# Indirect gather of routed expert rows into the `picked` ring, and its combine into the residual

A Trainium2 kernel in raw Bass, reviewed for correctness before it was run.

## The reference

~~~python
import numpy as np
import jax
import jax.numpy as jnp
def _softmax(x, axis=-1):
    return jax.nn.softmax(x, axis=axis)
def _gelu(x):
    return jax.nn.gelu(x, approximate=True)
def _silu(x):
    return jax.nn.silu(x)
def _sigmoid(x):
    return jax.nn.sigmoid(x)
def _layernorm(x, axis=-1, eps=1e-05):
    m = jnp.mean(x, axis=axis, keepdims=True)
    v = jnp.var(x, axis=axis, keepdims=True)
    return (x - m) / jnp.sqrt(v + eps)
def _scatter_add(tgt, idx, src, axis=0):
    return tgt.at[idx].add(src)
def _segment_sum(src, seg, n):
    return jax.ops.segment_sum(src, seg, n)
kernel_name = 'mk_prb_d1_jaxref_r8_edf36e'
def setup_inputs(seed: int=0):
    np.random.seed(seed)
    _w = jnp.asarray
    def _L0_attn_setup():
        import jax, jax.numpy as jnp
        import numpy as np
        import math
        NUM_HEADS = 16
        def rotate_half(x):
            x1 = x[..., ::2]
            x2 = x[..., 1::2]
            return jnp.concatenate([-x2, x1], axis=-1)
        def rope_sin_cos(T, D):
            inv_freq = 1.0 / 10000.0 ** (jnp.arange(0, D, 2, dtype=jnp.float32) / D)
            pos = jnp.arange(T, dtype=jnp.float32)
            freqs = pos[:, None] * inv_freq[None, :]
            emb = jnp.concatenate([freqs, freqs], axis=-1)
            return (jnp.sin(emb)[None, None, :, :], jnp.cos(emb)[None, None, :, :])
        key = jax.random.key(seed)
        k1, k2, k3, k4, k5 = jax.random.split(key, 5)
        B, T, C = (2, 256, 128)
        s = 1.0 / math.sqrt(C)
        return {'x': jax.random.normal(k1, (B, T, C), dtype=jnp.float32), 'Wqkv': jax.random.normal(k2, (C, 3 * C), dtype=jnp.float32) * s, 'bqkv': jnp.zeros((3 * C,), dtype=jnp.float32), 'Wout': jax.random.normal(k3, (C, C), dtype=jnp.float32) * s, 'bout': jnp.zeros((C,), dtype=jnp.float32)}
    _L0_attn_in = _L0_attn_setup()
    def _L0_ffn_setup():
        import jax, jax.numpy as jnp
        import numpy as np
        B, S, D = (2, 256, 128)
        I = 64
        E = 16
        TOP_K = 2
        def _mlp(x, wg, wu, wd):
            return jnp.einsum('bsi,id->bsd', jax.nn.silu(x @ wg) * (x @ wu), wd)
        key = jax.random.key(seed)
        ks = jax.random.split(key, 10)
        sc_d = 1.0 / np.sqrt(D)
        sc_i = 1.0 / np.sqrt(I)
        return {'x': jax.random.normal(ks[0], (B, S, D), dtype=jnp.float32), 'gate_w': jax.random.normal(ks[1], (D, E), dtype=jnp.float32) * sc_d, 'gate_b': jnp.zeros((E,), dtype=jnp.float32), 'shared_wg': jax.random.normal(ks[2], (D, I), dtype=jnp.float32) * sc_d, 'shared_wu': jax.random.normal(ks[3], (D, I), dtype=jnp.float32) * sc_d, 'shared_wd': jax.random.normal(ks[4], (I, D), dtype=jnp.float32) * sc_i, 'experts_wg': jax.random.normal(ks[5], (E, D, I), dtype=jnp.float32) * sc_d, 'experts_wu': jax.random.normal(ks[6], (E, D, I), dtype=jnp.float32) * sc_d, 'experts_wd': jax.random.normal(ks[7], (E, I, D), dtype=jnp.float32) * sc_i}
    _L0_ffn_in = _L0_ffn_setup()
    _d = {'L0_attn_x': _L0_attn_in['x'], 'L0_attn_Wqkv': _L0_attn_in['Wqkv'], 'L0_attn_bqkv': _L0_attn_in['bqkv'], 'L0_attn_Wout': _L0_attn_in['Wout'], 'L0_attn_bout': _L0_attn_in['bout'], 'L0_ffn_gate_w': _L0_ffn_in['gate_w'], 'L0_ffn_gate_b': _L0_ffn_in['gate_b'], 'L0_ffn_shared_wg': _L0_ffn_in['shared_wg'], 'L0_ffn_shared_wu': _L0_ffn_in['shared_wu'], 'L0_ffn_shared_wd': _L0_ffn_in['shared_wd'], 'L0_ffn_experts_wg': _L0_ffn_in['experts_wg'], 'L0_ffn_experts_wu': _L0_ffn_in['experts_wu'], 'L0_ffn_experts_wd': _L0_ffn_in['experts_wd']}
    _x0 = _d['L0_attn_x']
    _d['L0_attn_x'] = jax.random.normal(jax.random.fold_in(jax.random.key(seed), 1), (8, 256, 128), dtype=_x0.dtype)
    del _x0
    return _d
def reference(L0_attn_x, L0_attn_Wqkv, L0_attn_bqkv, L0_attn_Wout, L0_attn_bout, L0_ffn_gate_w, L0_ffn_gate_b, L0_ffn_shared_wg, L0_ffn_shared_wu, L0_ffn_shared_wd, L0_ffn_experts_wg, L0_ffn_experts_wu, L0_ffn_experts_wd):
    def _L0_attn_ref(x, Wqkv, bqkv, Wout, bout):
        import jax, jax.numpy as jnp
        import numpy as np
        import math
        NUM_HEADS = 16
        def rotate_half(x):
            x1 = x[..., ::2]
            x2 = x[..., 1::2]
            return jnp.concatenate([-x2, x1], axis=-1)
        def rope_sin_cos(T, D):
            inv_freq = 1.0 / 10000.0 ** (jnp.arange(0, D, 2, dtype=jnp.float32) / D)
            pos = jnp.arange(T, dtype=jnp.float32)
            freqs = pos[:, None] * inv_freq[None, :]
            emb = jnp.concatenate([freqs, freqs], axis=-1)
            return (jnp.sin(emb)[None, None, :, :], jnp.cos(emb)[None, None, :, :])
        B, T, C = x.shape
        H = NUM_HEADS
        D = C // H
        qkv = x @ Wqkv + bqkv
        qkv = qkv.reshape(B, T, 3, H, D).transpose(2, 0, 3, 1, 4)
        q, k, v = (qkv[0], qkv[1], qkv[2])
        sin, cos = rope_sin_cos(T, D)
        q = q * cos + rotate_half(q) * sin
        k = k * cos + rotate_half(k) * sin
        scores = jnp.einsum('bhtd,bhsd->bhts', q, k) / math.sqrt(D)
        probs = jax.nn.softmax(scores, axis=-1)
        attn = jnp.einsum('bhts,bhsd->bhtd', probs, v)
        attn = attn.transpose(0, 2, 1, 3).reshape(B, T, C)
        return attn @ Wout + bout
    def _L0_ffn_ref(x, gate_w, gate_b, shared_wg, shared_wu, shared_wd, experts_wg, experts_wu, experts_wd):
        import jax, jax.numpy as jnp
        import numpy as np
        B, S, D = (2, 256, 128)
        I = 64
        E = 16
        TOP_K = 2
        def _mlp(x, wg, wu, wd):
            return jnp.einsum('bsi,id->bsd', jax.nn.silu(x @ wg) * (x @ wu), wd)
        router_logits = jax.nn.sigmoid(x @ gate_w + gate_b)
        expert_values, expert_indices = jax.lax.top_k(router_logits, k=TOP_K)
        expert_values = expert_values / jnp.sum(expert_values, axis=-1, keepdims=True)
        hg = jnp.einsum('bsd,edi->bsei', x, experts_wg)
        hu = jnp.einsum('bsd,edi->bsei', x, experts_wu)
        all_outputs = jnp.einsum('bsei,eid->bsed', jax.nn.silu(hg) * hu, experts_wd)
        selected = jnp.take_along_axis(all_outputs, expert_indices[..., None], axis=2)
        expert_weighted = jnp.sum(expert_values[..., None] * selected, axis=2)
        return x + _mlp(x, shared_wg, shared_wu, shared_wd) + expert_weighted
    x = L0_attn_x
    xn = _layernorm(x, axis=-1)
    x = x + _L0_attn_ref(xn, L0_attn_Wqkv, L0_attn_bqkv, L0_attn_Wout, L0_attn_bout) + _L0_ffn_ref(xn, L0_ffn_gate_w, L0_ffn_gate_b, L0_ffn_shared_wg, L0_ffn_shared_wu, L0_ffn_shared_wd, L0_ffn_experts_wg, L0_ffn_experts_wu, L0_ffn_experts_wd)
    return x
_drawn_inputs = setup_inputs
def setup_inputs(seed=0):
    import zlib
    import numpy as np
    out = dict(_drawn_inputs(seed))
    spreads = {'L0_attn_bqkv': (0.0, 0.1), 'L0_attn_bout': (0.0, 0.1), 'L0_ffn_gate_b': (0.0, 0.1)}
    factors = {}
    for name, (base, spread) in spreads.items():
        noise = np.random.default_rng([zlib.crc32(name.encode()), seed]).standard_normal(out[name].shape)
        drawn = base * np.exp(spread * noise) if base else spread * noise
        out[name] = jnp.asarray(drawn.astype(out[name].dtype))
    for name, factor in factors.items():
        out[name] = (out[name] * factor).astype(out[name].dtype)
    return out
~~~

## The kernel before

This version passed the check below.

Parts that the change does not touch are left out, as marked.

~~~python
import numpy as np
import concourse.bass as bass
from concourse import mybir
from contextlib import ExitStack
B, T, C, H, D = 8, 256, 128, 16, 8
E, I, TOPK = 16, 64, 2
P = 128
GB = 2
G = B // GB
GT = GB * T
NTB = GT // P
NT = G * NTB
SB = T // P
NQ = 4
QB = H // NQ
NBLK = B * QB
LEAD = 4
NX = E + 1
PRODUCTS = ((0, 0), (1, 0), (2, 0), (0, 1), (1, 1), (0, 2))
RUNS = (((0, 3, 0), (3, 2, 0), (5, 1, 0)), ((0, 3, 0), (3, 2, 1), (5, 1, 2)))
WRITES = sum(len(runs) for runs in RUNS)
TERMS = len(PRODUCTS)
PARTS = 3
KROWS = TERMS * D
MROW = 2 * KROWS
MROWS = 2 * PARTS
KALL = MROW + MROWS
SCALE = float(D) ** -0.5
EPS = 1e-5
QT = 4
QUADS = 12
TILES = QT * QUADS
SLOTS = TILES * P
ALLQ = G + QUADS
RING = 3
OUTS = 3
FIRST, LAST = -LEAD, NBLK + 1
FIRST_SHARED, FIRST_SPARSE = 0, 10
XRING = 6
PICKS = 8
SPLIT_STAGES = 5
PART_STAGES = (1, 3, 4)
SPLIT_BLOCK = {
# ... lines 44 to 47 left out
RESIDUAL_BLOCK = {-1: 0, 0: 1, 1: 2, 2: 3}
SCRATCH_BLOCK = {2: -1, 3: 1, 4: 3, 5: 11, 6: 16, 7: 19}
ROUTE_STAGES = 12
ROUTE_STEP = -12
PLACE_STAGES = 7
PLACE_STEP = 1
SORTED_LEAD, STORED_LAG = 6, 9
SCATTER_BLOCK = 2
SCATTERS = 5
GATHER_BLOCK = 21
GATHERS = 2
GATHER_TILES = tuple(range(NT - NTB, NT)) + tuple(range(NT - NTB))
# ... lines 60 to 94 left out
PROLOGUE = (("X", 0), ("Q0", 0), ("Q1", 0), ("K0", 0), ("K1", 0), ("X", 1), ("X", 2), ("X", 3), ("GATE", 0),
            ("V", 0))
EPILOGUE = (("T2", B - 1), ("O1", B - 1))
PLAN = plan()
# ... lines 99 to 126 left out
def layer_kernel(nc, x, wqk, wv, bias, wout, bout, gate_w, gate_b, wgu, wd,
                 cos, sin, ident, identb, iota, steps128, earlier, before, tileno, kones, out):
    f32, bf16, u32, i32 = mybir.dt.float32, mybir.dt.bfloat16, mybir.dt.uint32, mybir.dt.int32
    ALU = mybir.AluOpType
    ACT = mybir.ActivationFunctionType
    AX = mybir.AxisListType
    S_USE, F_USE = score_uses(), ring_uses()
    q_dram = nc.dram_tensor("q_parts", [B, 4, NQ, KROWS, T], bf16).ap()
    k_dram = nc.dram_tensor("k_parts", [B, 4, NQ, KROWS, T], bf16).ap()
    xs_dram = nc.dram_tensor("x_sorted", [SLOTS, C], f32).ap()
    ys_dram = nc.dram_tensor("y_sorted", [SLOTS, C], f32).ap()
    ctx = ExitStack()
    with ctx:
        def sb(name, shape, dt=f32):
            return ctx.enter_context(nc.sbuf_tensor(name, shape, dt))
        def ps(name):
            return ctx.enter_context(nc.psum_tensor(name, [P, 512], f32))
        def sem(name):
            return ctx.enter_context(nc.semaphore(name))
# ... lines 146 to 200 left out
        placed = sb("placed", [P, NT, TOPK, E])
        slot_of = sb("slot_of", [P, NT, TOPK], u32)
        xs = sb("xs", [P, XRING, QT, C])
        xsT = sb("xsT", [P, 2, QT * P])
# ... lines 205 to 207 left out
        ys = sb("ys", [P, OUTS, QT, C])
        picked = sb("picked", [P, PICKS, TOPK, C])
        S1 = [ps("S1a"), ps("S1b")]
        S2 = [ps("S2a"), ps("S2b")]
        PV, F = ps("PV"), [ps("Fa"), ps("Fb"), ps("Fc")]
# ... lines 213 to 232 left out
        ys_done = [sem(f"ys_done{k}") for k in range(OUTS)]
        gathered = [sem(f"gathered{k}") for k in range(PICKS)]
        out_done = sem("out_done")
        dve_step, pool_step = sem("dve_step"), sem("pool_step")
# ... lines 237 to 243 left out
        def split_stage(engine, queue, stage, w, g, slot):
            cols = slice(slot * T, (slot + 1) * T)
            whole, left, part = rope[:, w, 0, cols], rest[:, w, cols], [parts[:, w, k, cols] for k in range(PARTS)]
            if stage == 0:
                return engine.tensor_tensor(whole, whole, rope[:, w, 1, cols], ALU.add)
            if stage == 1:
                if g:
# ... lines 251 to 625 left out
        def _(dve):
# ... lines 627 to 641 left out
            def variances(gs):
# ... lines 643 to 647 left out
                nc.vector.tensor_scalar(veps[:, gs[0]:gs[-1] + 1], mv[:, gs[0]:gs[-1] + 1, :, 1], EPS, None,
                                        ALU.add).then_inc(stats_ready, 1)
            def inverse_std(gs, count):
                dve.wait_ge(std_ready, count)
                after(nc.vector.reciprocal(rstd[:, gs[0]:gs[-1] + 1], std[:, gs[0]:gs[-1] + 1]))
            def route(stage):
                if stage == 0:
                    emptied(dve, ("GATE", 0))
                    step(nc.vector.tensor_scalar(sig[:], sig[:], 1.0, None, ALU.add))
                elif stage == 1:
                    settled()
# ... lines 659 to 664 left out
                elif stage < 10:
# ... lines 666 to 668 left out
                    if stage == 6:
                        last = nc.vector.tensor_tensor(den2[:], top[:, :, 0:1], top[:, :, 1:2], ALU.add)
                    step(last)
                elif stage == 10:
# ... lines 673 to 679 left out
                elif stage == 11:
                    settled()
                    nc.vector.tensor_tensor(mask[:, 0:NT, :], hot[:, :, 0, :], hot[:, :, 1, :], ALU.add).then_inc(mask_ready, 1)
                    step(nc.vector.scalar_tensor_tensor(wk[:], top[:, :, 0:TOPK], 0.5,
                                                        den2[:].broadcast_to([P, NT, TOPK]), ALU.mult, ALU.mult))
            def place_rows(stage):
# ... lines 686 to 691 left out
                elif stage == 1:
                    settled()
                    step(nc.vector.tensor_reduce(ntile[:], over[:], axis=AX.X, op=ALU.add))
                elif stage == 2:
                    settled()
                    step(nc.vector.tensor_tensor(over[:], before_sb[:], ntile[:].unsqueeze(1).broadcast_to([P, E, E]),
                                                 ALU.mult))
                elif stage == 3:
                    settled()
                    step(nc.vector.tensor_reduce(base[:], over[:], axis=AX.X, op=ALU.add))
                elif stage == 4:
                    settled()
                    nc.vector.tensor_tensor(place[:], counts[:, 0:NT, :], base[:].unsqueeze(1).broadcast_to([P, NT, E]),
                                            ALU.add)
                    step(nc.vector.scalar_tensor_tensor(ends[:], ntile[:], float(P), base[:], ALU.mult, ALU.add))
                elif stage == 5:
                    settled()
                    after(nc.vector.tensor_tensor(
                        placed[:], hot[:], place[:].unsqueeze(2).broadcast_to([P, NT, TOPK, E]), ALU.mult))
                    after(nc.vector.tensor_reduce(topf[:], placed[:], axis=AX.X, op=ALU.add))
                    nc.vector.tensor_copy(slot_of[:], topf[:]).then_inc(slot_ready, 1)
                elif stage == 6:
                    settled()
                    after(nc.vector.tensor_tensor(
                        passed[:], ends[0:1].unsqueeze(1).broadcast_to([1, TILES, E]),
                        tileno_sb[:].unsqueeze(2).broadcast_to([1, TILES, E]), ALU.is_le))
                    after(nc.vector.tensor_reduce(owner[:], passed[:], axis=AX.X, op=ALU.add))
                    nc.vector.tensor_scalar(owner_at[:], owner[:], float(E - 1), float(P), ALU.min,
                                            ALU.mult).then_inc(owner_ready, 1)
            def maxima_to_rows(h):
                if h >= 2:
                    dve.wait_ge(max_ld[(h - 2) % 4], 16 * ((h - 2) // 4 + 1))
                use = S_USE["M", h]
                dve.wait_ge(s1_ready, use + 1)
                nc.vector.tensor_copy(mT[0:MROWS * NQ, h % 2, :],
                                      S1[use % 2].bitcast(bf16)[0:MROWS * NQ, 0:T]).then_inc(s1_read, 1)
            def combine(p):
                t, slot = GATHER_TILES[p], p % PICKS
                dve.wait_ge(gathered[slot], 16 * TOPK * (p // PICKS + 1))
                g, at = t // NTB, t % NTB
                emptied(dve, ("D", g))
                if g < G - 1:
                    emptied(dve, ("O1", GB * g + 1))
                for k in range(TOPK):
                    if k:
                        dve.wait_ge(picked_added, TOPK * p + k)
                    nc.vector.scalar_tensor_tensor(resid[:, g, at, :], picked[:, slot, k, :], wk[:, t, k:k + 1],
                                                   resid[:, g, at, :], ALU.mult, ALU.add).then_inc(picked_added, 1)
            def read(kind, n):
                key = (kind, n)
                bank, done = bank_of(key), f_read[F_USE[key] % RING]
                if kind in ("Q0", "Q1", "K0", "K1"):
                    w, half = "QK".index(kind[0]), int(kind[1])
                    if n == 0:
                        dve.wait_ge(ld_rope, 32)
                        dve.wait_ge(ld_bias, 16)
                    else:
                        dve.wait_ge(parts_done[1], PARTS * (2 * n - 1 + w))
                    filled(dve, key)
                    nc.vector.scalar_tensor_tensor(rope[:, w, half, :], bank[:], bias_sb[:, 2 * w + half:2 * w + half + 1],
                                                   (cos_sb, sin_sb)[half][:], ALU.add, ALU.mult).then_inc(done, 1)
                elif kind == "U":
                    both = bank[:].rearrange("p (t u i) -> p t u i", u=2, i=I)
                    dve.wait_ge(th_ready, n + 1)
                    nc.vector.scalar_tensor_tensor(th[:, n % 2], th[:, n % 2], 1.0, both[:, :, 0, :],
                                                   ALU.add, ALU.mult).then_inc(th_scaled, 1)
                    if n >= 2:
                        filled(dve, ("H", n - 2))
                    dve.wait_ge(th_scaled, n + 1)
                    nc.vector.tensor_tensor(hid[:, n % 2].rearrange("p (t i) -> p t i", i=I), th[:, n % 2],
                                            both[:, :, 1, :], ALU.mult).then_inc(done, 1)
                elif kind == "D" and n < G:
                    filled(dve, key)
                    dve.wait_ge(bout_added, n + 1)
                    flat = resid[:, n].rearrange("p t c -> p (t c)")
                    nc.vector.scalar_tensor_tensor(flat, bank[:], 0.5, flat, ALU.mult, ALU.add).then_inc(done, 1)
                elif kind == "T1":
                    filled(dve, key)
                    both = bank[:].rearrange("p (u a k) -> p u a k", u=2 * SB, k=2 * D)
                    after(nc.vector.reciprocal(rden[:], both[:, :, :, D]))
                    if n:
                        filled(dve, ("T2", n - 1))
                    nc.vector.tensor_tensor(attn[:].rearrange("p t (u a d) -> p (t u) a d", u=2, d=D),
                                            both[:, :, :, 0:D],
                                            rden[:].unsqueeze(3).broadcast_to([P, 2 * SB, 2 * NQ, D]),
                                            ALU.mult).then_inc(done, 1)
                elif kind == "O1":
                    first, end = projected_tiles(n)
                    g = n // GB
                    into = resid[:, g, first:end, :].rearrange("p t c -> p (t c)")
                    emptied(dve, ("D", g))
                    if g == G - 1:
                        dve.wait_ge(picked_added, TOPK * NTB)
                    filled(dve, key)
                    nc.vector.tensor_tensor(into, into, bank[:, first * P:end * P], ALU.add).then_inc(done, 1)
            nc.vector.memset(k_hat[0:MROW, 0].rearrange("p a r t -> p (a r t)").bitcast(u32), 0).then_inc(hat_zeroed, 1)
            moments([0])
            variances([0])
            moments([1])
            inverse_std([0], 1)
            for t in range(NTB):
                nc.vector.tensor_scalar(xn[:, 0, t, :], x_sb[:, 0, t, :], mv[:, 0, t, 0:1], rstd[:, 0, t:t + 1],
                                        ALU.subtract, ALU.mult).then_inc(xn_first, 1)
            moments([2])
            moments([3])
            variances([1, 2, 3])
            read("Q0", 0)
            read("Q1", 0)
            inverse_std([1, 2, 3], 2)
            nc.vector.scalar_tensor_tensor(shift[:, 1:], mv[:, 1:, :, 0], -1.0, rstd[:, 1:], ALU.mult,
                                           ALU.mult).then_inc(shift_ready, 1)
            read("K0", 0)
            read("K1", 0)
            for key in (("Q1", 0), ("K1", 0)):
                emptied(dve, key)
            summed = [0, 0]
            for stage in range(SPLIT_STAGES):
                for w in range(2):
                    if stage - 1 in PART_STAGES:
                        dve.wait_ge(parts_done[0], 2 * PART_STAGES.index(stage - 1) + w + 1)
                    elif stage:
                        dve.wait_ge(dve_step, summed[w])
                    last = split_stage(nc.vector, dve, stage, w, 0, 0)
                    if stage in PART_STAGES:
                        last.then_inc(parts_done[0], 1)
                    else:
                        step(last)
                        summed[w] = counted[0]
            def at_step(blk, i):
                at = 4 * blk + i
                for kind, n in items_before(blk, i):
                    read(kind, n)
                for p in range(NT):
                    if combine_step(p) == at:
                        combine(p)
            for blk, i in steps():
                q = blk + LEAD
                at_step(blk, i)
                if 0 <= q < NBLK:
                    use = S_USE["max", q * NQ + i]
                    if i == 0 and q % 2 == 0 and q >= 8:
                        dve.wait_ge(md_ready, q // 2 - 3)
                    dve.wait_ge(s1_ready, use + 1)
                    nc.vector.tensor_reduce(mx[:, (q // QB) % 2, (q // 2) % 2, :, q % 2, i],
                                            S1[use % 2][:].rearrange("p (t s) -> p t s", t=SB),
                                            axis=AX.X, op=ALU.max, negate=True).then_inc(s1_read, 1)
                if i == 0 and transposed_half(blk) is not None:
                    maxima_to_rows(transposed_half(blk))
                stage = 4 * blk + i - ROUTE_STEP
                if 0 <= stage < ROUTE_STAGES:
                    route(stage)
                stage = 4 * blk + i - PLACE_STEP
                if 0 <= stage < PLACE_STAGES:
                    place_rows(stage)
            for kind, n in EPILOGUE:
                read(kind, n)
        @block.gpsimd
        def _(pool):
            counted = [0]
            def after(instruction):
                counted[0] += 1
                instruction.then_inc(pool_step, 1)
                pool.wait_ge(pool_step, counted[0])
            nc.gpsimd.memset(k_hat[0:MROW, 1].rearrange("p a r t -> p (a r t)").bitcast(u32), 0).then_inc(hat_zeroed, 1)
            nc.gpsimd.memset(ys[:, 0].rearrange("p t c -> p (t c)"), 0.0).then_inc(ys_zeroed, 1)
            nc.gpsimd.memset(one_row[:], 1.0)
            nc.gpsimd.memset(ones_sb[:], 1.0)
            nc.gpsimd.memset(mask[:, NT, :], 0.0).then_inc(consts_ready, 1)
            after(nc.gpsimd.memset(vx[:].rearrange("p g t r a k -> p (g t r a k)"), 0.0))
            for r in range(2):
                last = nc.gpsimd.memset(vx[:, :, :, r, :, 2 * D * r + D:2 * D * r + 2 * D].rearrange(
                    "p g t a k -> p (g t) a k"), 1.0)
            last.then_inc(vx_const, 1)
            pool.wait_ge(vx_const, 1)
            after(nc.gpsimd.memset(wd_sb[0][I:P, :], 0.0))
            nc.gpsimd.memset(wd_sb[1][0:I, :], 0.0).then_inc(wd_zeroed, 1)
            pool.wait_ge(wd_zeroed, 1)
            def split_batch(w, g, slot):
                for kind in ("Q0", "Q1") if w == 0 else ("K0", "K1"):
                    emptied(pool, (kind, g))
                for stage in range(SPLIT_STAGES):
                    instruction = split_stage(nc.gpsimd, pool, stage, w, g, slot)
                    if stage not in PART_STAGES:
                        after(instruction)
                        continue
                    instruction.then_inc(parts_done[slot], 1)
                    if stage < SPLIT_STAGES - 1:
                        pool.wait_ge(parts_done[slot], PARTS * (2 * g + w) + PART_STAGES.index(stage) + 1)
            def residual(g):
                if g == 0:
                    pool.wait_ge(xn_first, NTB)
                    pool.wait_ge(ld_wout, 32)
                else:
                    pool.wait_ge(xn_later, NTB * g)
                after(nc.gpsimd.tensor_tensor(resid[:, g], x_sb[:, g], xn[:, g], ALU.add))
                nc.gpsimd.tensor_tensor(resid[:, g], resid[:, g], bout_sb[:].unsqueeze(1).broadcast_to([P, NTB, C]),
                                        ALU.add).then_inc(bout_added, 1)
            def split_maxima(h):
                slot, half = (h // 2) % 2, h % 2
                m = mx[:, slot, half].rearrange("p t r j -> p (t r) j")
                part = [md[:, :, :, k, :].rearrange("p t r j -> p (t r) j") for k in range(PARTS)]
                left = mrest[:].rearrange("p (a j) -> p a j", j=NQ)
                pool.wait_ge(s1_read, S_USE["max", 2 * NQ * (h + 1) - 1] + 1)
                if h:
                    pool.wait_ge(s1_ready, S_USE["M", h - 1] + 1)
                after(nc.gpsimd.tensor_scalar(part[0], m, 1.0, 1.0, ALU.mult, ALU.mult))
                after(nc.gpsimd.tensor_tensor(left, m, part[0], ALU.subtract))
                after(nc.gpsimd.tensor_scalar(part[1], left, 1.0, 1.0, ALU.mult, ALU.mult))
                nc.gpsimd.tensor_tensor(part[2], left, part[1], ALU.subtract).then_inc(md_ready, 1)
            def scatter(t, k):
                pool.wait_ge(xs_zeroed, 16)
                pool.wait_ge(slot_ready, 1)
                nc.gpsimd.indirect_dma_start(xs_dram, bass.IndirectOffsetOnAxis(ap=slot_of[:, t, k:k + 1], axis=0),
                                             xn[:, t // NTB, t % NTB, :], None).then_inc(scattered, 16)
            def gather(p, k):
                if p == 0 and k == 0:
                    for j in range(OUTS):
                        pool.wait_ge(ys_done[j], 16 * (QUADS // OUTS))
                if p >= PICKS and k == 0:
                    pool.wait_ge(picked_added, TOPK * (p - PICKS + 1))
                nc.gpsimd.indirect_dma_start(picked[:, p % PICKS, k, :], None, ys_dram, bass.IndirectOffsetOnAxis(
                    ap=slot_of[:, GATHER_TILES[p], k:k + 1], axis=0)).then_inc(gathered[p % PICKS], 16)
            for w in range(2):
                split_batch(w, 0, 1)
            for blk in range(FIRST, LAST + 1):
                if negated_half(blk) is not None:
                    split_maxima(negated_half(blk))
                for (g, w, slot), at in SPLIT_BLOCK.items():
                    if blk == at:
                        split_batch(w, g, slot)
                if blk in RESIDUAL_BLOCK:
                    residual(RESIDUAL_BLOCK[blk])
                first = SCATTERS * (blk - SCATTER_BLOCK)
                for n in range(max(first, 0), min(first + SCATTERS, TOPK * NT)):
                    scatter(n // TOPK, n % TOPK)
                first = GATHERS * (blk - GATHER_BLOCK)
                for p in range(max(first, 0), min(first + GATHERS, NT)):
                    for k in range(TOPK):
                        gather(p, k)
    return nc
def score_order():
    half, parity, j, d = np.unravel_index(np.arange(C), (2, 2, NQ, D))
    return (8 * half + 2 * j + parity) * D + d
def rope_tables():
    d = score_order() % D
    freq = (np.float32(1.0) / np.float32(10000.0) ** (np.arange(0, D, 2, dtype=np.float32) / np.float32(D))).astype(np.float32)
    angle = (np.arange(T, dtype=np.float32)[None, :] * freq[d % (D // 2)][:, None]).astype(np.float32)
    sign = np.where(d < D // 2, -1.0, 1.0).astype(np.float32)[:, None]
    return (np.tile(np.cos(angle).astype(np.float32), (1, GB)),
            np.tile((np.sin(angle) * sign).astype(np.float32), (1, GB)))
def kernel(**inputs):
    import concourse.bacc as bacc
    from concourse.bass_utils import run_bass_kernel_spmd
    a = {k: np.asarray(v) for k, v in inputs.items()}
    c = score_order()
    d = c % D
    source = c - d + np.where(d < D // 2, 2 * d + 1, 2 * (d - D // 2))
    w, bq = a["L0_attn_Wqkv"], a["L0_attn_bqkv"]
    q, k, v = (slice(i * C, (i + 1) * C) for i in range(3))
    cos, sin = rope_tables()
    kones = np.zeros((MROWS, H // 2, 2, T), np.float32)
    for r in range(2):
        kones[PARTS * r:PARTS * (r + 1), :, r] = 1.0
    bf = mybir.dt.np(mybir.dt.bfloat16)
    gate = np.concatenate([a["L0_ffn_experts_wg"], a["L0_ffn_shared_wg"][None]], axis=0)
    up = np.concatenate([a["L0_ffn_experts_wu"], a["L0_ffn_shared_wu"][None]], axis=0)
    down = np.concatenate([a["L0_ffn_experts_wd"], a["L0_ffn_shared_wd"][None]], axis=0)
    order = np.arange(P)
    arrays = {
        "x": a["L0_attn_x"].reshape(G, NTB, P, C).transpose(0, 2, 1, 3),
        "wqk": np.stack([w[:, q][:, c], w[:, q][:, source], w[:, k][:, c], w[:, k][:, source]], axis=1),
        "wv": w[:, v],
        "bias": np.stack([bq[q][c], bq[q][source], bq[k][c], bq[k][source], bq[v]], axis=1),
        "wout": a["L0_attn_Wout"], "bout": a["L0_attn_bout"].reshape(1, C),
        "gate_w": a["L0_ffn_gate_w"], "gate_b": a["L0_ffn_gate_b"].reshape(1, 1, E),
        "wgu": np.concatenate([gate, up], axis=2).transpose(1, 0, 2).reshape(C, NX * P),
        "wd": down.transpose(1, 0, 2).reshape(I, NX * C),
        "cos": cos, "sin": sin,
        "ident": np.eye(P, dtype=np.float32), "identb": np.eye(P).astype(bf),
        "iota": np.tile(np.arange(E, dtype=np.float32), (P, 1)),
        "steps128": np.tile(P * np.arange(E, dtype=np.float32), (P, 1)),
        "earlier": (order[:, None] < order[None, :]).astype(np.float32).astype(bf),
        "before": np.tile(P * (np.arange(E)[None, :] < np.arange(E)[:, None]).astype(np.float32), (P, 1, 1)),
        "tileno": P * np.arange(TILES, dtype=np.float32)[None, :],
        "kones": kones.astype(bf),
    }
    nc = bacc.Bacc("TRN2", target_bir_lowering=False, num_devices=1)
    feeds, args = {}, []
    for name, array in arrays.items():
        array = np.ascontiguousarray(array)
        feeds[f"in_{name}"] = array
        args.append(nc.dram_tensor(f"in_{name}", array.shape, mybir.dt.from_np(array.dtype), kind="ExternalInput").ap())
    args.append(nc.dram_tensor("out", [G, P, NTB, C], mybir.dt.float32, kind="ExternalOutput").ap())
    layer_kernel(nc, *args)
    got = run_bass_kernel_spmd(nc, [feeds], core_ids=[0]).results[0]["out"]
    return got.transpose(0, 2, 1, 3).reshape(B, T, C)
~~~

## The change

After the expert MLP has stored its rows in `ys_dram`, Pool fetches, for each token tile and each of its two chosen experts, the rows named by `slot_of` into an eight-slot SBUF ring, `picked`. The vector engine scales each row by its routing weight and adds it to `resid`. This version issues the gathers as DMAs with `compute_op=ALU.add`, so that the addition is done in the DMA datapath as rows arrive. Ring slots, semaphores and schedule stay as they were.

~~~diff
--- before.py
+++ after.py
@@ -909,9 +909,9 @@
                         pool.wait_ge(ys_done[j], 16 * (QUADS // OUTS))
                 if p >= PICKS and k == 0:
                     pool.wait_ge(picked_added, TOPK * (p - PICKS + 1))
                 nc.gpsimd.indirect_dma_start(picked[:, p % PICKS, k, :], None, ys_dram, bass.IndirectOffsetOnAxis(
-                    ap=slot_of[:, GATHER_TILES[p], k:k + 1], axis=0)).then_inc(gathered[p % PICKS], 16)
+                    ap=slot_of[:, GATHER_TILES[p], k:k + 1], axis=0), compute_op=ALU.add).then_inc(gathered[p % PICKS], 16)
             for w in range(2):
                 split_batch(w, 0, 1)
             for blk in range(FIRST, LAST + 1):
                 if negated_half(blk) is not None:
~~~

## The check

The check is the build for the chip, then a run in the instruction-level simulator with its race detector on. The run must end, and the outputs must be finite and agree with the reference within bounds. The ways it can end:

A. it passes
B. a data race: two accesses to the same memory (SBUF, PSUM or DRAM) that nothing orders, a PSUM bank conflict among them
C. a semaphore race: a wait that different increments can meet, or an increment or clear that is not ordered with a wait and can change what the wait sees
D. deadlock or hang: instructions wait on each other for ever, whether the build finds the cycle, the simulator stops, or the run times out
E. NaN or inf turns up in an output or on the way
F. wrong values: finite, but they differ from the reference by more than the check allows
G. a read of memory that was never written or still holds another tile's data, or an access out of bounds
H. the build refuses the kernel: no space, an operand or instruction that the hardware rules do not allow, or a check of the builder such as low-precision accumulation
I. the chip stops the program with an error

## The review, before the run

**What the operation now reads.** The old gather overwrote `picked[:, p % PICKS, k, :]`. With `compute_op=ALU.add` each element becomes old content plus fetched row. The destination is now an input, so its content before every gather matters.

**Who initialises `picked`.** It is allocated by `picked = sb("picked", [P, PICKS, TOPK, C])`. Pool's opening memsets cover `k_hat`, `ys[:, 0]`, `one_row`, `ones_sb`, `mask`, `vx` and `wd_sb`, but not `picked`. The only vector memset shown is on `k_hat`. The earlier version needed no initial value, so the omitted lines have no reason to supply one. `ys[:, 0]` is zeroed, but it is a different tensor.

**First pass, p = 0..7.** NT = 16 and PICKS = 8, so these gathers are the first access to every slot. The simulator holds NaN in unwritten memory, and NaN + row = NaN. `combine(p)` then computes `picked * wk + resid` into `resid[:, g, at, :]`, and nothing there masks a NaN. GATHER_TILES starts with tiles 12..15 and then 0..3, so groups 3 and 0 are hit first.

**Second pass, p = 8..15.** The slot still holds the row of p − 8, since `combine` only reads `picked`. NaN stays NaN, so tiles 4..11 are lost too. Had the ring started at zero, these eight tiles would instead get row(p − 8) + row(p), which is finite and wrong. One initial memset would therefore not be enough; each slot would need clearing before reuse.

**Is the accumulation needed elsewhere?** No. The two experts use separate `k` planes, and the sum over `k` is already taken by the two `scalar_tensor_tensor` calls into `resid`. There is no partial sum in `picked` for the DMA to extend.

**Ordering on the ring.** Reuse waits on `picked_added >= TOPK * (p - PICKS + 1)`. For p = 8 that is 2, meaning both combines of p = 0. The `k = 1` gather follows in Pool's program order. The accumulate's read and write of the slot come after the vector read, so this is safe.

**`gathered` counts.** Each slot's semaphore gets 2 × 16 per pass. `combine` waits for 32 and then 64. The second pass cannot start before the first combine has passed its wait, so increments of different passes cannot mix. Safe and unchanged.

**`picked_added`.** It rises by one per combine step. `k = 1` waits for `TOPK * p + 1`, which is consistent. Safe.

**Source data.** The first gather waits on all three `ys_done` semaphores at 16 × 4, so `ys_dram` is stored before any read. Safe.

**Repeated destinations.** Each gather names one row per partition, and the two `k` planes are disjoint. No element is accumulated twice within a DMA, and no two accumulates in flight overlap. Safe.

**Legality.** The Trainium skill's "DMA: Bandwidth & Descriptors" restricts accumulate during DMA to GpSimd's software path, and this DMA is issued from `nc.gpsimd`. Both sides are f32, so there is no cast. The same page describes accumulating DMAs, direct or indirect, with SBUF destinations among them. A builder refusal of the gather form is possible, but nothing shown points to it.

**Which symptom comes first.** The cause is a read of unwritten SBUF, but it is the implicit read of a DMA's destination. The likely visible sign is NaN in `picked`, then in `resid` and `out`. A report that names the unwritten read directly is the main rival. A finite mismatch needs memory that starts finite.

**Least trust:** the `compute_op=ALU.add` gather into `picked[:, p % PICKS, k, :]`, which has no clear before either pass.

Chances: A 4%, B 3%, C 1%, D 1%, E 55%, F 11%, G 16%, H 8%, I 1%.

Forecast: E.

## The result

The version read memory that it had not written, or went out of bounds.

~~~text
RuntimeError: Attempt to read data for sbuf tensor picked (id: 77) accessed memory that's uninitialized
~~~

## Why

**The fault.** The change adds one argument, `compute_op=ALU.add`, to the gather that Pool issues in `gather(p, k)`. Before it, the DMA only wrote `picked[:, p % PICKS, k, :]`. With it, the DMA reads that slot, adds the fetched row and writes the sum back, so the destination has become an input.

No printed line gives `picked` a value before its first gather. It is allocated by `picked = sb("picked", [P, PICKS, TOPK, C])`, and the memsets at the head of Pool's and the vector engine's code go to other tensors. Some lines are left out, but the tool's own report that `picked` was uninitialized at the read settles the point for the bytes it met.

**Order of events.** Pool issues gathers in rising `p`, with `k` inside. `PICKS` is 8 and `TOPK` is 2, so `p` = 0..7 are the first accesses to the 16 (slot, k) planes. By that count each of those 16 gathers would read bytes nobody has written. The first in code order is `p` = 0, `k` = 0, which serves tile 12, since `GATHER_TILES` starts at `NT - NTB` = 16 - 4.

The other reader, `combine(p)`, waits for `gathered[slot]` to reach `16 * TOPK * (p // PICKS + 1)`, so it runs after the slot's gathers have completed. It is unchanged and passed before. The read in the message is therefore, by inference, the accumulate's read of its own destination. The read was refused, so no NaN got as far as a sum or an output.

**The second fault behind it.** Even with a zero start the result would be wrong. `combine` reads `picked` and never clears it, so slot `p % PICKS` still holds the row of `p - 8` when `p` = 8..15 come round. Those eight tiles would get row(p - 8) + row(p). A memset of `picked` at the start would silence the message for the first pass and leave this error (not run).

**The repair.** The smallest one is to remove `compute_op=ALU.add`, which gives back the earlier version. That version passed the check, so this repair is shown to work. It is a cure: the plain copy adds nothing of its destination's old content, in either pass.

Nothing is lost by it. The two experts land in separate `k` planes, and the two `scalar_tensor_tensor` calls in `combine` already scale them and add them into `resid`. There is no partial sum in `picked` for the DMA to extend. Keeping the accumulate would need each (slot, `k`) plane zeroed before every gather into it, ordered after the combine that last read it (not run), for no gain in the sum.

**What has nothing to do with it.** The waits on `picked_added`, `gathered` and `ys_done`, and the index `slot_of[:, GATHER_TILES[p], k:k + 1]`, are the same in both versions.

**Not settled.** The message names neither the instruction nor the trip, partition or byte. The run stopped there, so the second-pass sum was never observed.

## On a chip

The fault would do harm on a chip: the Trainium skill's page "DMA: Bandwidth & Descriptors" says that an accumulating DMA reads its destination and writes it later, so the first pass would add whatever SBUF happened to hold. By the code, the second pass would add what the gather of `p - 8` left in the slot. The result would be wrong numbers, with nothing shown that would raise an error; this was not run.

## The review in hindsight

The review named the cause and chose another letter. It saw that "The destination is now an input", that the listed memsets skip `picked`, and that `p` = 0..7 are the first accesses to every slot. It also saw that one initial memset would not be enough. All of that stands.

The step that went wrong is what it drew from "The simulator holds NaN in unwritten memory, and NaN + row = NaN." It took it as likelier that the DMA's read of its destination would be let through and that the arithmetic would show the damage. The review later called it "the implicit read of a DMA's destination" and still gave NaN 55% against 16% for a refused read, with no line to show that such a read is exempt.

The order of operations pointed the other way. The accumulate must read `picked` before it can add, so the read of unwritten bytes comes before any NaN result. The review's own sentence "The cause is a read of unwritten SBUF" already described the earlier event.

## What to carry to other kernels

When a copy is turned into an accumulate, treat its destination as a new input: find the line that writes it before the first use, and the line that clears it before each reuse of a ring slot. Check also where the sum is already taken; if a later step adds the parts, the accumulate may have nothing to extend. When several symptoms follow from one missing write, the first read of the unwritten bytes comes before any value computed from them, and here the simulator stopped at that read.
